# A change to a kernel

A Trainium2 kernel in raw Bass for eight cores. Each change is traced through the code before it is run; then its result is given, and at the end why.

## The inputs

From the reference program:

~~~python
kernel_name = 'mk_hybrid_d1_jaxref_r8_ad1b65'
~~~

The reference program's inputs, by name, type and shape, before any split over the cores:

~~~text
L0_attn_a_x: float32 [4, 1024, 128]
L0_attn_a_w_qkv: float32 [384, 128]
L0_attn_a_b_qkv: float32 [384]
L0_attn_a_w_o: float32 [128, 128]
L0_attn_a_b_o: float32 [128]
L0_attn_b_Wq: float32 [128, 128]
L0_attn_b_bq: float32 [128]
L0_attn_b_Wk: float32 [128, 128]
L0_attn_b_bk: float32 [128]
L0_attn_b_Wv: float32 [128, 128]
L0_attn_b_bv: float32 [128]
L0_attn_b_Wo: float32 [128, 128]
L0_attn_b_bo: float32 [128]
L0_ffn_Wg: float32 [8, 128]
L0_ffn_W1: float32 [8, 352, 128]
L0_ffn_W2: float32 [8, 352, 128]
L0_ffn_W3: float32 [8, 128, 352]
~~~

## The kernel

This version passes the check below. Parts that the changes do not touch are left out, as marked.

~~~python
from contextlib import ExitStack
import concourse.bass as bass
from concourse import mybir
F32 = mybir.dt.float32
F32R = mybir.dt.float32r
I32 = mybir.dt.int32
U32 = mybir.dt.uint32
ALU = mybir.AluOpType
ACT = mybir.ActivationFunctionType
AX_X = mybir.AxisListType.X
CORES = 8
P = 128
B, N, D = 4, 1024, 128
SHARE = CORES // B
OWN = N // SHARE
TILES, OWN_TILES = N // P, OWN // P
E, HID, TOP = 8, 352, 2
# ... lines 18 to 21 left out
CT = 4
CHUNK = CT * P
HID_PARTS = -(-HID // P)
HID_PAD = HID_PARTS * P
# ... lines 26 to 29 left out
MAX_SLOTS = slots(TILES)
EVEN_SLOTS = MAX_SLOTS + MAX_SLOTS % 2
HID_RING = 3
GH = 4
GROUPS = NB // GH
STRIP = P // GH
# ... lines 36 to 38 left out
SCALE = float(DB) ** -0.5
# ... lines 40 to 42 left out
    def sb(self, name, shape, dt=F32):
        return self.ctx.enter_context(self.nc.sbuf_tensor(name, shape, dt))
    def sem(self, name):
        return self.ctx.enter_context(self.nc.semaphore(name))
# ... lines 47 to 56 left out
    for count in shape:
        n *= count
    return n
class Pack:
# ... lines 61 to 63 left out
    def __getitem__(self, name):
        at = 0
# ... lines 66 to 75 left out
class Steps:
    def __init__(self, eng, sem):
        self.eng, self.sem, self.n = eng, sem, 0
    def did(self, ins):
        ins.then_inc(self.sem, 1)
        self.n += 1
        return self.n
    def wait(self, n):
        self.eng.wait_ge(self.sem, n)
# ... lines 85 to 87 left out
    def sb(self, name, shape, dt=F32):
        return self.ctx.enter_context(self.nc.sbuf_tensor(f"{self.tag}_{name}", shape, dt))
    def psum(self, name, shape):
        return self.ctx.enter_context(self.nc.psum_tensor(f"{self.tag}_{name}", shape, F32))
    def sem(self, name):
        return self.c.sem(f"{self.tag}_{name}")
def keep_warm(nc, dst, src, count):
    for _ in range(count):
        nc.tensor.matmul(dst, src[:, 0:P], src, start=True, stop=True)
class Norm:
    def __init__(self, nc, c, tag, tiles, by_pool=False):
# ... lines 99 to 111 left out
    def variances(self, own, tiles):
        nc = self.nc
        own.wait(own.n)
        for t in tiles:
            done = own.did(nc.vector.bn_aggr(self.moments[:, t, :], self.stats[:, t, :]))
        own.wait(done)
        at = slice(tiles[0], tiles[-1] + 1)
        nc.vector.tensor_scalar(self.std[:, at], self.moments[:, at, 1], EPS, None, ALU.add).then_inc(self.var_ready, 1)
    def root_by_pool(self, pool, tiles, count):
        at = slice(tiles[0], tiles[-1] + 1)
        pool.wait_ge(self.var_ready, count)
        self.nc.gpsimd.tensor_tensor(self.std[:, at], self.std[:, at], self.c.minus_half[:, at], ALU.pow).then_inc(self.std_ready, 1)
    def root(self, act, tiles, count):
        at = slice(tiles[0], tiles[-1] + 1)
        act.wait_ge(self.var_ready, count)
        self.nc.scalar.activation(self.std[:, at], self.std[:, at], ACT.Sqrt).then_inc(self.std_ready, 1)
    def invert(self, dve, own, tiles, count):
        at = slice(tiles[0], tiles[-1] + 1)
        dve.wait_ge(self.std_ready, count)
        if self.by_pool:
            return
        own.wait(own.did(self.nc.vector.reciprocal(self.std[:, at], self.std[:, at])))
    def invert_for_scalar(self, dve, own, tiles, count, ready):
        at = slice(tiles[0], tiles[-1] + 1)
        self.invert(dve, own, tiles, count)
        self.nc.vector.scalar_tensor_tensor(out=self.shift[:, at], in0=self.moments[:, at, 0], scalar=-1.0, in1=self.std[:, at],
                                            op0=ALU.mult, op1=ALU.mult).then_inc(ready, 1)
    def apply_by_scalar(self, dst, t):
        return self.nc.scalar.activation(dst, self.c.x[:, t, :], ACT.Identity, bias=self.shift[:, t:t + 1],
                                         scale=self.std[:, t:t + 1])
# ... lines 142 to 144 left out
class Padded:
# ... lines 146 to 148 left out
        def sb(name, shape, dt=F32):
            return ctx.enter_context(nc.sbuf_tensor(name, shape, dt))
        self.k_pad = [[sb(f"k_pad{u}_{h}", [P, N], F32R) for h in range(GH)] for u in range(2)]
        self.v_all = sb("v_all", [P, TILES, NB, STRIP])
        self.hid = [sb(f"hid{u}", [P, HID_PAD]) for u in range(HID_RING)]
    def zero(self, done):
        for hid in self.hid:
            self.nc.gpsimd.memset(hid[:, HID:], 0.0).then_inc(done, 1)
        for pads in self.k_pad:
            for pad in pads:
                self.nc.gpsimd.memset(pad[:].bitcast(F32), 0.0).then_inc(done, 1)
        half = TILES // 2
        for a in (0, half):
            self.nc.gpsimd.memset(self.v_all[:, a:a + half], 0.0).then_inc(done, 1)
def attention_a(nc, c, io, padded, norm, next_norm):
    HALVES = ((0, CT), (CT, TILES))
    with ExitStack() as ctx:
# ... lines 166 to 170 left out
        xnt = s.sb("xnt", [P, N])
# ... lines 172 to 176 left out
        warm = s.sb("warm", [P, CHUNK])
# ... lines 178 to 181 left out
        p_y = [s.psum(f"p_y{u}", [P, CT, D]) for u in range(2)]
        x_in = [s.sem(f"x_in{u}") for u in range(2)]
        first_here = s.sem("first_here")
# ... lines 185 to 201 left out
        later_in = s.sem("later_in")
# ... lines 203 to 207 left out
        def _(sp):
            sp.dma_start(c.x[:, 0:CT, :], io["x"][:, 0:CT, :]).then_inc(x_in[0], 16)
            sp.dma_start(first_in.all[:], io["pack_first"]).then_inc(first_here, 16)
            sp.dma_start(c.x[:, CT:, :], io["x"][:, CT:, :]).then_inc(x_in[1], 16)
            sp.dma_start(fold_in.all[:], io["pack_fold"]).then_inc(fold_here, 16)
            sp.dma_start(c.pack_r.all[:], io["pack_r"]).then_inc(later_in, 16)
            for e in range(0, E, E // 4):
                at = slice(e, e + E // 4)
                sp.dma_start(c.w_in[:, at], io["w_in"][:, at]).then_inc(later_in, 16)
            for e in range(0, E, E // 2):
# ... lines 218 to 224 stand in the diff
            padded.zero(zeroed)
        @block.scalar
        def _(act):
            act.wait_ge(warmed, 1)
            nc.scalar.activation(rooted[:], warm[:, 0:1], ACT.Sqrt)
            for u, (lo, hi) in enumerate(HALVES):
                norm.root(act, range(lo, hi), u + 1)
            for u, (lo, hi) in enumerate(HALVES):
                act.wait_ge(xt_ready, u + 1)
                nc.scalar.activation(xnt[:, lo * P:hi * P], p_t[u][:], ACT.Copy).then_inc(xnt_ready, 1)
            act.wait_ge(vkwo_ready, 1)
            nc.scalar.activation(vk_wo[:], p_fold[:, 1], ACT.Copy).then_inc(vkwo_copied, 1)
            act.wait_ge(fold_ready, 1)
            nc.scalar.activation(fold[:], p_fold[:, 2], ACT.Copy).then_inc(fold_copied, 1)
# ... lines 239 to 242 left out
            next_norm.root(act, range(CT, TILES), 2)
        @block.vector
        def _(dve):
            own = Steps(dve, own_step)
            nc.vector.memset(warm[:], 1.0).then_inc(warmed, 1)
            for u, (lo, hi) in enumerate(HALVES):
                dve.wait_ge(x_in[u], 16)
                norm.statistics(own, range(lo, hi))
            for u, (lo, hi) in enumerate(HALVES):
                norm.invert(dve, own, range(lo, hi), u + 1)
                for t in range(lo, hi):
                    last = norm.apply(xn[:, t, :], t)
                last.then_inc(xn_ready, 1)
            dve.wait_ge(first_here, 16)
            for n in range(TILES):
# ... lines 258 to 260 left out
                nc.vector.tensor_tensor(kv[n % 4][:], p_kv[n % 2][:, 0:2 * D], bkv, ALU.add).then_inc(kv_copied, 1)
            dve.wait_ge(fold_here, 16)
            dve.wait_ge(vk_ready, TILES)
            nc.vector.tensor_tensor(vk[:], p_fold[:, 0], mask, ALU.mult).then_inc(vk_masked, 1)
            dve.wait_ge(fold_copied, 1)
            nc.vector.tensor_tensor(bias[:], p_fold[:, 3], bo, ALU.add).then_inc(biased, 1)
# ... lines 267 to 270 left out
            for u, (lo, hi) in enumerate(HALVES):
                dve.wait_ge(y_ready, u + 1)
                own.wait(own.n)
                nc.vector.tensor_tensor(c.x[:, lo:hi, :], c.x[:, lo:hi, :], p_y[u][:], ALU.add).then_inc(x_done, 1)
# ... lines 275 to 279 left out
        def _(pe):
            def vk_of(n):
                pe.wait_ge(kv_copied, n + 1)
                nc.tensor.matmul(p_fold[:, 0], kv[n % 4][:, D:2 * D], kv[n % 4][:, 0:D],
                                 start=n == 0, stop=n == TILES - 1).then_inc(vk_ready, 1)
            pe.wait_ge(warmed, 1)
            keep_warm(nc, p_y[0][:].rearrange("p t d -> p (t d)"), warm[:], WARM_FIRST)
            pe.wait_ge(first_here, 16)
            for u, (lo, hi) in enumerate(HALVES):
                pe.wait_ge(xn_ready, u + 1)
                for t in range(lo, hi):
                    last = nc.tensor.transpose(p_t[u][:, (t - lo) * P:(t - lo + 1) * P], xn[:, t, :], c.ident)
                last.then_inc(xt_ready, 1)
            for n in range(TILES):
# ... lines 294 to 296 left out
                nc.tensor.matmul(p_kv[n % 2][:, 0:2 * D], xnt[:, n * P:(n + 1) * P], wkv,
# ... lines 298 to 300 left out
            vk_of(TILES - 1)
# ... lines 302 to 308 left out
            for u, (lo, hi) in enumerate(HALVES):
                for t in range(lo, hi):
                    last = nc.tensor.matmul(p_y[u][:, t - lo, :], xnt[:, t * P:(t + 1) * P], fold[:], start=True, stop=True)
                last.then_inc(y_ready, 1)
            keep_warm(nc, p_t[0][:], xnt[:, 0:CHUNK], WARM_LAST)
def feed_forward(nc, c, padded, tag, T, norm, next_norm=None, out=None):
    S = slots(T)
    ROWS = TOP * T * P
    HALF = T // 2
    HALVES = ((0, HALF), (HALF, T))
# ... lines 319 to 336 stand in the diff
        best_atf = s.sb("best_atf", [P, T, TOP])
        onehot = s.sb("onehot", [P, T, TOP, E])
        chosen = s.sb("chosen", [P, E, PITCH], F32R)
        running = s.sb("running", [P, E, PITCH], F32R)
        keep = s.sb("keep", [P, E, PITCH])
        before, ones = s.sb("before", [P, P], F32R), s.sb("ones", [P, P], F32R)
        padded_count = s.sb("padded_count", [P, E + 1])
        minus_round = s.sb("minus_round", [P, E + 1])
        bases = s.sb("bases", [P, E + 1])
        place_of = s.sb("place_of", [P, T, E])
        placed = s.sb("placed", [P, T, TOP, E])
        place = s.sb("place", [P, T, TOP])
        code = s.sb("code", [P, T, TOP])
        minus_low = s.sb("minus_low", [P, T, TOP])
# ... lines 351 to 357 stand in the diff
        expert = s.sb("expert", [1, S], I32)
# ... lines 359 to 370 stand in the diff
        xnt_copied = sem("xnt_copied")
        scores_ready = sem("scores_ready")
        consts_ready = sem("consts_ready")
        chosen_ready = sem("chosen_ready")
        rank_ready = sem("rank_ready")
        item_ready = sem("item_ready")
        table_ready = sem("table_ready")
        index_ready = sem("index_ready")
        expert_ready = sem("expert_ready")
        x_stored = sem("x_stored")
        gathered = [sem(f"gathered{u}") for u in range(AHEAD + 2)]
        both_ready = sem("both_ready")
        silu_done = sem("silu_done")
        mult_done = sem("mult_done")
# ... lines 385 to 393 stand in the diff
        def turns(j):
            hidden, x = 0 <= j - HID_LAG < S, 0 <= j + XT_LEAD < S
# ... lines 396 to 401 stand in the diff
            for u, (lo, hi) in enumerate(HALVES):
# ... lines 403 to 414 stand in the diff
        def _(pool):
# ... lines 416 to 424 stand in the diff
                gather(j)
# ... lines 426 to 438 stand in the diff
            nc.scalar.activation(ones[:], c.pack_r["ones"], ACT.Copy).then_inc(consts_ready, 1)
            for u, (lo, hi) in enumerate(HALVES):
                act.wait_ge(xnt_ready, u + 1)
                nc.scalar.activation(xnt[:, lo * P:hi * P], p_xnt[u][:, 0:HALF * P], ACT.Copy).then_inc(xnt_copied, 1)
            nc.scalar.activation(silu_warm[:], c.ident[:, 0:1], ACT.Silu)
            for j in STEPS:
                if 0 <= j < S:
# ... lines 446 to 454 stand in the diff
                    next_norm.root(act, range(lo, hi), u + 1)
                    if u == 0:
                        for t in range(lo, hi):
                            if t == lo:
                                act.wait_ge(next_shifted, 1)
                            next_norm.apply_by_scalar(c.xn[:, t, :], t)
        @block.vector
        def _(dve):
            own = Steps(dve, own_step)
            def then(ins):
                own.wait(own.did(ins))
            own.did(nc.vector.memset(minus_round[:], -ROUND))
            own.did(nc.vector.memset(padded_count[:, 0:1], ROUND))
            own.did(nc.vector.memset(chosen[:].bitcast(F32), 0.0))
            ones_set = own.did(nc.vector.memset(keep[:], 1.0))
            own.wait(ones_set)
            own.did(nc.vector.memset(keep[:, :, 0:1], 0.0))
            norm.invert(dve, own, range(HALF, T), 2)
            for t in range(HALF, T):
                norm.apply(c.xn[:, t, :], t).then_inc(xn_ready, 1)
            for u, (lo, hi) in enumerate(HALVES):
                score = p_score[u][:, 0:HALF * E].rearrange("p (t e) -> p t e", t=HALF)
                dve.wait_ge(scores_ready, u + 1)
                for t in range(lo, hi):
                    last = own.did(nc.vector.max(best[:, t, :], score[:, t - lo, :]))
                own.wait(last)
                for t in range(lo, hi):
                    own.did(nc.vector.max_index(best_at[:, t, :], best[:, t, :], score[:, t - lo, :]))
            own.wait(own.n)
            then(nc.vector.tensor_copy(best_atf[:], best_at[:, :, 0:TOP]))
            then(nc.vector.tensor_tensor(onehot[:], c.iota.unsqueeze(1).unsqueeze(1).broadcast_to([P, T, TOP, E]),
                                         best_atf[:].unsqueeze(3).broadcast_to([P, T, TOP, E]), ALU.is_equal))
# ... lines 487 to 492 stand in the diff
            then(nc.vector.tensor_tensor_scan(bases[:], padded_count[:], minus_round[:], 0.0, ALU.add, ALU.add))
            then(nc.vector.tensor_tensor(place_of[:], rank[:, 0:T, :], bases[:, 0:E].unsqueeze(1).broadcast_to([P, T, E]), ALU.add))
            then(nc.vector.tensor_tensor(placed[:], onehot[:], place_of[:].unsqueeze(2).broadcast_to([P, T, TOP, E]), ALU.mult))
            then(nc.vector.tensor_reduce(place[:], placed[:], axis=AX_X, op=ALU.add))
            then(nc.vector.tensor_scalar(code[:], place[:], -(P - 1) / 2.0, ROUND, ALU.add, ALU.add))
            then(nc.vector.scalar_tensor_tensor(out=minus_low[:], in0=code[:], scalar=-ROUND, in1=place[:], op0=ALU.add, op1=ALU.subtract))
            items = code[:].rearrange("p t k -> p (t k)")
            then(nc.vector.tensor_tensor(in_slot[:], c.pack_r["slot_code"][:, 0:CODES].unsqueeze(1).broadcast_to([P, ITEMS, CODES]),
                                         items.unsqueeze(2).broadcast_to([P, ITEMS, CODES]), ALU.is_equal))
            own.did(nc.vector.tensor_tensor(
                slot_value[:], in_slot[:], rows.rearrange("p t k -> p (t k)").unsqueeze(2).broadcast_to([P, ITEMS, CODES]), ALU.mult))
            own.wait(own.n)
            low = minus_low[:].rearrange("p t k -> p (t k)")
# ... lines 506 to 549 stand in the diff
                        pe.wait_ge(xn_ready, t - lo + 1)
                    last = nc.tensor.transpose(p_xnt[u][:, (t - lo) * P:(t - lo + 1) * P], c.xn[:, t, :], c.ident)
                last.then_inc(xnt_ready, 1)
            for u, (lo, hi) in enumerate(HALVES):
                pe.wait_ge(xnt_copied, u + 1)
                for t in range(lo, hi):
# ... lines 556 to 584 stand in the diff
                hidden, x = turns(j)
                if hidden:
                    pe.wait_ge(mult_done, j - HID_LAG + 1)
                    if j >= S:
                        pe.wait_ge(turn_copied, turned_at(j - 2))
                    for n in range(HID_PARTS):
                        last = nc.tensor.transpose(p_turn[j % 2][:, n * P:(n + 1) * P], hid[(j - HID_LAG) % HID_RING][:, n * P:(n + 1) * P], c.ident)
                if x:
                    nxt = j + XT_LEAD
                    pe.wait_ge(gathered[nxt % len(gathered)], 16 * (nxt // len(gathered) + 1))
                    last = nc.tensor.transpose(p_turn[j % 2][:, HID_PAD:HID_PAD + P], x_slot[:, nxt, :], c.ident)
# ... lines 596 to 610 stand in the diff
    UNITS = GROUPS * OWN_TILES // UT
    HALF = N // 2
    PAIR = HALF // UQ
    PAIRS = TILES // PAIR
    SLOTS = GH * PAIRS
    LEAD = 7
    TWICE_AT = (1, 3, 5, 7, 9, 11)
    RING = 3
    O_COPY_AT, O_T_AT, O_AT = 2, 4, 5
    PASS_1 = {(0, i): [LEAD + i] for i in range(SLOTS - LEAD + 1)}
# ... lines 621 to 627 left out
    MAX_T_AT = [at + (1 if step == 0 else 3) for step, at in enumerate(MAX_AT)]
    ADD_MAX_AT = [at + (1 if step == 0 else 4) for step, at in enumerate(MAX_AT)]
    OUT_T_AT, OUT_COPY_AT, OUT_AT, OUT_ADD_AT = 8, 9, 11, 12
    assert UT * GH * 2 == SLOTS and RING * 2 < 8
    with ExitStack() as ctx:
        s = Stage(nc, c, ctx, tag)
        sem = s.sem
        whole = [s.sb(f"whole{u}", [P, HALF]) for u in range(2)]
        xn = c.xn
        xnt = [s.sb(f"xnt{u}", [P, HALF]) for u in range(2)]
# ... lines 638 to 640 left out
        low = [s.sb(f"low{n}", [P, HALF], F32R) for n in range(2)]
# ... lines 642 to 650 left out
        bank = [s.psum(f"bank{n}", [P, HALF]) for n in range(8)]
# ... lines 652 to 696 left out
        x_added = sem("x_added")
# ... lines 698 to 704 left out
        def late(step, slot, after=0):
# ... lines 706 to 725 left out
        def own_strip(h, half):
            at = slice(half * HALF, (half + 1) * HALF)
# ... lines 728 to 733 left out
        def _(sp):
            for g in range(1, GROUPS):
                sp.wait_ge(pool_stack_ready, len(PARTS) * g)
                if g >= 2:
                    sp.wait_ge(st_ready, (g - 1) * SLOTS * OWN_TILES // UT)
                for h in range(GH):
                    sp.dma_start(k_pad[g % 2][h][strip(h), :].bitcast(F32), k_st[g % 2][strip(h), :].bitcast(F32)).then_inc(alone_in[g], 16)
            sp.wait_ge(alone_in[GROUPS - 1], 16 * GH)
        @block.gpsimd
        def _(pool):
# ... lines 744 to 746 left out
            for n in range(FIRST, len(PROJ)):
# ... lines 748 to 755 left out
                nc.gpsimd.tensor_tensor(stack_of(n), whole[n % 2][:], low[n % 2][:].bitcast(F32),
                                        ALU.subtract).then_inc(pool_stack_ready, 1)
                if n == len(PROJ) - 1:
                    own = c.x[:, 0:OWN_TILES, :]
                    pool.wait_ge(bias_copied, 1)
                    nc.gpsimd.tensor_tensor(own, own, bias[:].unsqueeze(1).broadcast_to([P, OWN_TILES, D]),
                                            ALU.add).then_inc(biased, 1)
# ... lines 763 to 765 left out
        def _(act):
            def copy_xt(u):
                act.wait_ge(xt_ready, u + 1)
                nc.scalar.activation(xnt[u][:], bank[3 + u][:], ACT.Copy).then_inc(xnt_ready, 1)
            def alone_of(half):
                act.wait_ge(stack_ready, 2 + half)
                for h in padded.BY_SCALAR:
                    dst, src = own_strip(h, half)
                    nc.scalar.activation(dst, src, ACT.Copy).then_inc(scalar_alone, 1)
            def low_of(n):
# ... lines 776 to 782 left out
                nc.scalar.activation(low[n % 2][:], proj_bank(n)[:], ACT.Identity, bias=low_bias, scale=low_rows).then_inc(low_ready, 1)
# ... lines 784 to 787 left out
            def copy_v(u):
                act.wait_ge(v_ready, u + 1)
                act.wait_ge(ones_ready, 1)
                nc.scalar.activation(v_all[:, u * CT:(u + 1) * CT, :, 0:DB],
                                     bank[3 + u][:].rearrange("p (t h d) -> p t h d", t=CT, h=NB), ACT.Copy).then_inc(v_copied, 1)
            def exp(n):
# ... lines 794 to 796 left out
                nc.scalar.activation(prob[n % (2 * GH)][:].rearrange("p a q -> p (a q)"), e_bank(n)[:], ACT.Exp,
                                     scale=SCALE).then_inc(exp_done, 1)
            def copy_o(n):
# ... lines 800 to 802 left out
                nc.scalar.activation(o_t[n % 2][:], p_o[:, 0:UQ], ACT.Copy).then_inc(o_copied, 1)
            def copy_nat_t(n, src):
                act.wait_ge(nat_t_ready, n + 1)
                nc.scalar.activation(o_nat_t[n][:], src[:, 0:UQ], ACT.Copy).then_inc(nat_t_copied, 1)
# ... lines 807 to 833 left out
        def _(dve):
            own = Steps(dve, own_step)
            def stack(n):
# ... lines 837 to 839 left out
                nc.vector.scalar_tensor_tensor(out=stack_of(n), in0=proj_bank(n)[:], scalar=by_row, in1=low[n % 2][:].bitcast(F32),
                                               op0=ALU.add, op1=ALU.subtract).then_inc(stack_ready, 1)
# ... lines 842 to 849 left out
            def negate_max(u):
# ... lines 851 to 853 left out
                own.wait(own.n)
                own.did(nc.vector.tensor_scalar(rows[:, :, :, MAX_ROW].bitcast(F32R), unit_max[:], -1.0, None, ALU.mult))
                own.wait(own.n)
                nc.vector.scalar_tensor_tensor(out=rows[:, :, :, MAX_ROW + 1].bitcast(F32R), in0=unit_max[:], scalar=-1.0,
                                               in1=rows[:, :, :, MAX_ROW], op0=ALU.mult, op1=ALU.subtract).then_inc(m_ready, 1)
            def add_max(u):
                g, at = unit(u)
                dve.wait_ge(mt_ready, u + 1)
                queries = q_st[g][:, at:at + UQ]
                nc.vector.tensor_tensor(queries, p_m[:, 0:UQ], queries.bitcast(F32), ALU.add).then_inc(qm_ready, 1)
            def scale_output(u):
                g, at = unit(u)
# ... lines 866 to 868 left out
                own.wait(own.n)
                dst = o_nat[:, at // P:at // P + UT, g * GH * DB:(g + 1) * GH * DB].rearrange("p t (h d) -> p t h d", h=GH)
                nc.vector.tensor_tensor(dst, heads[:, :, :, 0:DB], inv_den[:].unsqueeze(3).broadcast_to([P, UT, GH, DB]),
                                        ALU.mult).then_inc(o_done, 1)
            def add_y(n, src):
                dve.wait_ge(y_ready, n + 1)
                tiles = range(n * UT, (n + 1) * UT)
                at = slice(tiles[0], tiles[-1] + 1)
                nc.vector.tensor_tensor(c.x[:, at, :], c.x[:, at, :], src[:, 0:UQ].rearrange("p (t d) -> p t d", t=UT),
                                        ALU.add).then_inc(x_added, 1)
                dve.wait_ge(x_added, n + 1)
                next_norm.statistics(own, tiles)
            norm.invert(dve, own, range(CT, TILES), 2)
            for t in range(CT, TILES):
                last = norm.apply(xn[:, t, :], t)
            last.then_inc(xn_ready, 1)
# ... lines 885 to 894 left out
            nc.vector.tensor_tensor(bias[:], p_m[:, 0:D], c.pack_b["bo_b"], ALU.add).then_inc(bias_copied, 1)
# ... lines 896 to 914 left out
        def _(pe):
            def transposes(u):
                if u:
                    pe.wait_ge(xn_ready, 1)
                for t in range(CT):
                    last = nc.tensor.transpose(bank[3 + u][:, t * P:(t + 1) * P], xn[:, u * CT + t, :], c.ident)
                last.then_inc(xt_ready, 1)
            def project(n):
# ... lines 923 to 939 left out
                nc.tensor.matmul(proj_bank(n)[:], w[:, g, :], xnt[half][:], start=True, stop=True).then_inc(proj_ready, 1)
            def values(u):
                pe.wait_ge(xnt_ready, u + 1)
                for t in range(CT):
                    last = nc.tensor.matmul(bank[3 + u][:, t * P:(t + 1) * P], xnt[u][:, t * P:(t + 1) * P], c.pack_b["wv_b"],
                                            start=True, stop=True)
                last.then_inc(v_ready, 1)
# ... lines 947 to 949 left out
            def scores(n):
                u, t, h, half = tile_of(n)
                g, at = unit(u)
# ... lines 953 to 959 left out
                nc.tensor.matmul(p_s[n % RING][:], q_st[g][:, at + t * P:at + (t + 1) * P],
                                 k_pad[g % 2][h][:, half * HALF:(half + 1) * HALF], start=True, stop=True).then_inc(s_ready, 1)
            def transpose_max(u):
# ... lines 963 to 967 left out
                for t in range(UT):
                    last = nc.tensor.transpose(p_m[:, t * P:(t + 1) * P], neg_max[u % 2][:, t].rearrange("p h r -> p (h r)"), c.ident)
                last.then_inc(mt_ready, 1)
            def scores_t(n):
                u, i = n // SLOTS, n % SLOTS
                g, at = unit(u)
# ... lines 974 to 980 left out
                for a in range(PAIR):
                    first = (pair * PAIR + a) * P
                    last = nc.tensor.matmul(e_bank(n)[:, a * UQ:(a + 1) * UQ], k_pad[g % 2][h][:, first:first + P],
                                            q_st[g][:, at:at + UQ], start=True, stop=True)
                last.then_inc(st_ready, 1)
            def output(u, pair):
# ... lines 987 to 990 left out
                for a in range(PAIR):
                    blk = pair * PAIR + a
                    for h in range(GH):
                        last = nc.tensor.matmul(p_o[STRIP * h:STRIP * (h + 1), 0:UQ], v_all[:, blk, g * GH + h, :],
                                                prob[pair % 2 * GH + h][:, a, :], start=blk == 0, stop=blk == TILES - 1)
                last.then_inc(pv_done, 1)
            def transpose_output(u):
                pe.wait_ge(o_copied, u + 1)
                if u == UNITS - 1:
                    pe.wait_ge(x_added, 1)
                pe.wait_ge(qm_ready, min(u + 2, UNITS))
                pe.wait_ge(whole_ready, max(n for n, at in LATE.items() if at < (u + 2, O_T_AT)) - FIRST + 1)
                for t in range(UT):
                    last = nc.tensor.transpose(p_m[:, t * P:(t + 1) * P], o_t[u % 2][:, t * P:(t + 1) * P], c.ident)
                last.then_inc(ot_ready, 1)
            def transpose_nat(n, dst):
                pe.wait_ge(o_done, UNITS - 1 + n)
                for t in range(UT):
                    last = nc.tensor.transpose(dst[:, t * P:(t + 1) * P], o_nat[:, n * UT + t, :], c.ident)
                last.then_inc(nat_t_ready, 1)
            def project_out(n, dst):
                pe.wait_ge(nat_t_copied, n + 1)
                for t in range(UT):
                    last = nc.tensor.matmul(dst[:, t * D:(t + 1) * D], o_nat_t[n][:, t * P:(t + 1) * P], c.pack_b["wo_b"],
                                            start=True, stop=True)
                last.then_inc(y_ready, 1)
# ... lines 1017 to 1050 left out
            keep_warm(nc, p_e[0][:], q_st[0][:], WARM_LAST)
            transpose_output(UNITS - 1)
            keep_warm(nc, p_e[0][:], q_st[0][:], WARM_LAST)
            transpose_nat(1, p_s[2])
            keep_warm(nc, p_e[0][:], q_st[0][:], WARM_LAST)
            project_out(1, p_s[0])
            keep_warm(nc, p_e[0][:], q_st[0][:], 2 * WARM_LAST)
def program(nc, io, out):
    with ExitStack() as ctx:
        c = Chip(nc, ctx)
        c.x = c.sb("x", [P, TILES, D])
        c.xn = c.sb("xn", [P, TILES, D])
        c.minus_half = c.sb("minus_half", [P, OWN_TILES])
# ... lines 1064 to 1071 stand in the diff
            attention_a(nc, c, io, padded, norms[0], norms[1])
            feed_forward(nc, c, padded, "f1", TILES, norms[1], norms[2])
            softmax_attention(nc, c, "s", norms[2], norms[3], padded)
            feed_forward(nc, c, padded, "f2", OWN_TILES, norms[3], out=out)
def layouts(a):
    import numpy as np
    g = {k: np.asarray(v) for k, v in a.items()}
    w_qkv, b_qkv = g["L0_attn_a_w_qkv"], g["L0_attn_a_b_qkv"]
    wo_a = g["L0_attn_a_w_o"].T.reshape(NA, D // NA, D).transpose(1, 0, 2).reshape(D, D)
    w_in = np.stack([g["L0_ffn_W1"].transpose(2, 0, 1), g["L0_ffn_W2"].transpose(2, 0, 1)], 2)
    w_out = np.zeros((E, HID_PAD, D), np.float32)
    w_out[:, :HID] = g["L0_ffn_W3"].transpose(0, 2, 1)
    w_out = w_out.reshape(E, HID_PARTS, P, D).transpose(2, 0, 1, 3)
# ... lines 1085 to 1091 stand in the diff
    for keys, (name, low) in enumerate((("q", Q_LOW), ("k", K_LOW))):
        w = g[f"L0_attn_b_W{name}"].reshape(D, GROUPS, GH, DB)
        b = g[f"L0_attn_b_b{name}"].reshape(GROUPS, GH, DB)
        for n in range(SPLITS):
            w_b[keys, :, :, :, n * DB:(n + 1) * DB] = w
            bias[keys, 0, :, :, n * DB:(n + 1) * DB] = b
        rows = slice(low * DB, (low + 1) * DB)
        bias[keys, 1, :, :, rows] = b
        low_rows[:, rows, keys] = 1.0
    bias[1, 0, :, :, MAX_ROW:MAX_ROW + MAX_PARTS] = 1.0
    shared = {
        "wkv_a": w_qkv[D:].T, "wq_a": w_qkv[:D], "wo_a": wo_a,
        "bkv_a": np.broadcast_to(b_qkv[D:], (P, 2 * D)), "bq_a": np.broadcast_to(b_qkv[:D, None], (D, P)),
        "bo_a": np.broadcast_to(g["L0_attn_a_b_o"], (P, D)),
        "head_mask": (np.arange(P)[:, None] % NA == np.arange(P)[None, :] % NA).astype(np.float32),
        "ident": np.eye(P, dtype=np.float32),
# ... lines 1108 to 1111 left out
        "bv_b": np.broadcast_to(g["L0_attn_b_bv"][:, None], (D, P)),
        "wo_b": g["L0_attn_b_Wo"],
        "bo_b": np.broadcast_to(g["L0_attn_b_bo"], (P, D)),
        "wg": g["L0_ffn_Wg"].T,
        "w_in": w_in, "w_out": w_out,
        "iota": np.broadcast_to(np.arange(E, dtype=np.float32), (P, E)),
        "before": (token[:, None] < token[None, :]).astype(np.float32),
        "ones": np.ones((P, P), np.float32),
# ... lines 1120 to 1124 left out
    for pack, parts in PACKS.items():
# ... lines 1126 to 1128 left out
    for core in range(CORES):
# ... lines 1130 to 1134 left out
def kernel(**inputs):
# ... lines 1136 to 1145 left out
    parts = [r.results[core]["out"].transpose(1, 0, 2).reshape(OWN, D) for core in range(CORES)]
    return np.concatenate(parts).reshape(B, N, D)
~~~

## The check

Each version is built for the chip and then run in the instruction-level simulator with its race detector on. The run must end, and the outputs must be finite and agree with the reference within bounds. A version can fail by a data race, a semaphore race, a deadlock, NaN or inf, wrong values, a read of memory that it has not written, or a refusal by the build. The simulator fills memory that was never written with NaN and refuses most reads of bytes that still belong to an earlier tile.

## Change 1, to the kernel above

~~~diff
--- before.py
+++ after.py
@@ -218,7 +218,9 @@
                 at = slice(e, e + E // 2)
                 sp.dma_start(c.w_out[:, at], io["w_out"][:, at]).then_inc(later_in, 16)
             sp.dma_start(c.pack_b.all[:], io["pack_b"]).then_inc(later_in, 16)
-            sp.wait_ge(later_in, 16 * 8)
+            sp.wait_ge(first_here, 16)
+            sp.dma_start(c.x_rows[0:1, :], c.ident[0:1, 0:D]).then_inc(later_in, 16)
+            sp.wait_ge(later_in, 16 * 9)
         @block.gpsimd
         def _(pool):
             nc.gpsimd.memset(c.minus_half[:], -0.5).then_inc(zeroed, 1)
@@ -319,18 +321,21 @@
     ITEMS = T * TOP
     CODES = S + S % 2
     AHEAD = 6
-    WARM_RANK, WARM_TABLE, WARM_GATHER = 1, 1, 3
+    WARM_RANK, WARM_TABLE, WARM_GATHER = 1, 2, 1
     PITCH = T + 2
     GROUP = 4
-    XT_LEAD, HID_LAG, DOWN_LAG = 2, 2, 4
-    STEPS = range(-XT_LEAD, S + DOWN_LAG)
+    XT_LEAD, HID_LAG, DOWN_LAG, SUM_LAG = 1, 1, 2, 3
+    SUM_RING = 3
+    SUM_COLS = min(T * P, 512)
+    SUMS = T * P // SUM_COLS
+    STEPS = range(-XT_LEAD, S + SUM_LAG)
     with ExitStack() as ctx:
         s = Stage(nc, c, ctx, tag)
         sem = s.sem
         first = T == TILES
         rows = c.pack_r["rows1" if first else "rows2"]
-        x_rows, y_rows = c.x_rows[0:T * P, :], c.y_rows
-        x_table = x_rows.rearrange("(p t) d -> p t d", t=T)
+        x_rows = c.x_rows[0:1 + T * P, :]
+        x_table = x_rows[1:, :].rearrange("(p t) d -> p t d", t=T)
         xnt = s.sb("xnt", [P, T * P])
         best = s.sb("best", [P, T, 8])
         best_at = s.sb("best_at", [P, T, 8], U32)
@@ -351,7 +356,14 @@
         in_slot = s.sb("in_slot", [P, ITEMS, CODES])
         slot_value = s.sb("slot_value", [P, ITEMS, CODES], F32R)
         at_row = s.sb("at_row", [P, ITEMS, P], F32R)
-        place_index = s.sb("place_index", [P, TOP, T], I32)
+        weight_parts = s.sb("weight_parts", [P, 2, ITEMS], F32R)
+        slot_weight = s.sb("slot_weight", [P, ITEMS, 2, CODES], F32R)
+        token_at = s.sb("token_at", [P, CODES])
+        weight_at = s.sb("weight_at", [P, CODES])
+        token_codes = s.sb("token_codes", [P, T * P])
+        spread = [s.sb(f"spread{u}", [P, T * P], F32R) for u in range(SUM_RING)]
+        y_parts = [s.sb(f"y_parts{u}", [P, 2, D], F32R) for u in range(SUM_RING)]
+        y_sum = [s.sb(f"y_sum{u}", [P, HALF * P]) for u in range(2)]
         x_index = s.sb("x_index", [P, CODES], I32)
         ended = s.sb("ended", [1, S, E - 1])
         experts_over = s.sb("experts_over", [1, S])
@@ -359,12 +371,14 @@
         x_slot = s.sb("x_slot", [P, S, D])
         hid = padded.hid
         turned = [s.sb(f"turned{u}", [P, HID_PAD + P]) for u in range(3)]
-        y_slot = s.sb("y_slot", [P, S, D])
-        y_in = [s.sb(f"y_in{u}", [P, TOP, HALF, D]) for u in range(2)]
         silu_warm = s.sb("silu_warm", [P, 1])
         bank = [s.psum(f"bank{n}", [P, 512]) for n in range(8)]
         p_xnt, p_score, p_rank, p_table = bank[0:2], bank[2:4], bank[4], bank[5]
-        p_gate, p_up, p_turn, p_y = bank[0:2], bank[2:4], bank[4:6], bank[6:8]
+        p_weight = bank[6]
+        p_gate, p_up, p_turn = bank[0:2], bank[2:4], bank[4:6]
+        p_y = [bank[2 + u][:, HID_PAD:HID_PAD + D] for u in range(2)]
+        p_sum = [bank[6 + u][:, 0:SUM_COLS] for u in range(SUMS)]
+        p_back = bank[0:2]
         own_step = sem("own_step")
         xn_ready = sem("xn_ready")
         xnt_ready = sem("xnt_ready")
@@ -385,9 +399,16 @@
         turn_ready = sem("turn_ready")
         turn_copied = sem("turn_copied")
         y_ready = sem("y_ready")
-        y_copied = sem("y_copied")
-        y_stored = sem("y_stored")
-        y_here = [sem(f"y_here{u}") for u in range(2)]
+        codes_ready = sem("codes_ready")
+        weights_ready = sem("weights_ready")
+        weight_table_ready = sem("weight_table_ready")
+        weight_at_ready = sem("weight_at_ready")
+        high_done = sem("high_done")
+        low_done = sem("low_done")
+        spread_done = sem("spread_done")
+        summed = sem("summed")
+        sum_copied = [sem(f"sum_copied{u}") for u in range(2)]
+        back_ready = sem("back_ready")
         x_added = sem("x_added")
         next_shifted = sem("next_shifted")
         stored = sem("stored")
@@ -396,6 +417,9 @@
             return hidden, x
         def turned_at(j):
             return j + XT_LEAD + 1
+        def sum_half(u):
+            first = u * HALF * P
+            return p_sum[first // SUM_COLS][:, first % SUM_COLS:first % SUM_COLS + HALF * P]
         block = ctx.enter_context(nc.Block())
         @block.sync
         def _(sp):
@@ -403,12 +427,9 @@
                 if u:
                     sp.wait_ge(xn_ready, HALF)
                 sp.dma_start(x_table[:, lo:hi], c.xn[:, lo:hi, :]).then_inc(x_stored, 16)
-            for j in range(S):
-                sp.wait_ge(y_copied, j + 1)
-                sp.dma_start(y_rows[j * P:(j + 1) * P, :], y_slot[:, j, :]).then_inc(y_stored, 16)
             if out is not None:
                 for u, (lo, hi) in enumerate(HALVES):
-                    sp.wait_ge(x_added, (u + 1) * HALF)
+                    sp.wait_ge(x_added, u + 1)
                     sp.dma_start(out[:, lo:hi, :], c.x[:, lo:hi, :]).then_inc(stored, 16)
                 sp.wait_ge(stored, 32)
         @block.gpsimd
@@ -416,9 +437,9 @@
             def gather(j):
                 nc.gpsimd.indirect_dma_start(x_slot[:, j, :], None, x_rows,
                                              bass.IndirectOffsetOnAxis(ap=x_index[:, j:j + 1].bitcast(U32), axis=0)).then_inc(gathered[j % len(gathered)], 16)
-            def fetch(u, k, t):
-                nc.gpsimd.indirect_dma_start(y_in[u][:, k, t - HALVES[u][0], :], None, y_rows[0:S * P, :],
-                                             bass.IndirectOffsetOnAxis(ap=place_index[:, k, t:t + 1].bitcast(U32), axis=0)).then_inc(y_here[u], 16)
+            for t in range(T):
+                nc.gpsimd.tensor_scalar(token_codes[:, t * P:(t + 1) * P], c.pack_r["minus_iota"], -float(T), float(t + 1),
+                                        ALU.mult, ALU.add).then_inc(codes_ready, 1)
             pool.wait_ge(x_stored, 32)
             pool.wait_ge(index_ready, 1)
             for j in range(AHEAD):
@@ -426,13 +447,8 @@
             for j in range(S):
                 if j + AHEAD < S:
                     if j:
-                        pool.wait_ge(y_copied, j)
+                        pool.wait_ge(high_done, j)
                     gather(j + AHEAD)
-            pool.wait_ge(y_stored, 16 * S)
-            for u, (lo, hi) in enumerate(HALVES):
-                for t in range(lo, hi):
-                    for k in range(TOP):
-                        fetch(u, k, t)
         @block.scalar
         def _(act):
             nc.scalar.activation(before[:], c.pack_r["before"], ACT.Copy).then_inc(consts_ready, 1)
@@ -446,9 +462,16 @@
                     act.wait_ge(both_ready, j + 1)
                     nc.scalar.activation(hid[j % HID_RING][:, 0:HID], p_gate[j % 2][:, 0:HID], ACT.Silu).then_inc(silu_done, 1)
                 done = j - DOWN_LAG
-                if done >= 0:
+                if 0 <= done < S:
+                    if done == 0:
+                        act.wait_ge(weight_at_ready, 1)
                     act.wait_ge(y_ready, done + 1)
-                    nc.scalar.activation(y_slot[:, done, :], p_y[done % 2][:, 0:D], ACT.Copy).then_inc(y_copied, 1)
+                    if done >= SUM_RING:
+                        act.wait_ge(summed, done - SUM_RING + 1)
+                    nc.scalar.activation(y_parts[done % SUM_RING][:, 0, :], p_y[done % 2], ACT.Copy,
+                                         scale=weight_at[:, done:done + 1]).then_inc(high_done, 1)
+            act.wait_ge(summed, S)
+            nc.scalar.activation(y_sum[0][:], sum_half(0), ACT.Copy).then_inc(sum_copied[0], 1)
             if next_norm is not None:
                 nc.scalar.activation(silu_warm[:], c.ident[:, 0:1], ACT.Sqrt)
                 for u, (lo, hi) in enumerate(HALVES):
@@ -487,6 +510,10 @@
             then(nc.vector.tensor_tensor(chosen[:, :, 1:T + 1].rearrange("p e t -> p t e"), onehot[:, :, 0, :], onehot[:, :, 1, :], ALU.add))
             nc.vector.tensor_tensor_scan(running[:].rearrange("p e t -> p (e t)"), keep[:].rearrange("p e t -> p (e t)"),
                                          chosen[:].bitcast(F32).rearrange("p e t -> p (e t)"), 0.0, ALU.mult, ALU.add).then_inc(chosen_ready, 1)
+            weights = best[:, :, 0:TOP]
+            high, low = (weight_parts[:, n, :].rearrange("p (t k) -> p t k", k=TOP) for n in range(2))
+            then(nc.vector.tensor_copy(high, weights))
+            own.did(nc.vector.tensor_tensor(low, weights, high.bitcast(F32), ALU.subtract))
             dve.wait_ge(rank_ready, 1)
             rank = p_rank[:, 0:E * PITCH].rearrange("p (e t) -> p t e", e=E)
             then(nc.vector.tensor_scalar(padded_count[:, 1:], rank[:, T, :], (P - 1) / 2.0, ROUND, ALU.add, ALU.add))
@@ -506,44 +533,59 @@
             for n in range(0, ITEMS, GROUP):
                 nc.vector.tensor_tensor(at_row[:, n:n + GROUP, :], c.pack_r["minus_iota"].unsqueeze(1).broadcast_to([P, GROUP, P]),
                                         low[:, n:n + GROUP].unsqueeze(2).broadcast_to([P, GROUP, P]), ALU.is_equal).then_inc(item_ready, 1)
+            for n in range(2):
+                nc.vector.tensor_tensor(slot_weight[:, :, n, :], in_slot[:],
+                                        weight_parts[:, n, :].bitcast(F32).unsqueeze(2).broadcast_to([P, ITEMS, CODES]),
+                                        ALU.mult).then_inc(weights_ready, 1)
             dve.wait_ge(table_ready, 1)
             nc.vector.tensor_copy(x_index[:], p_table[:, 0:CODES]).then_inc(index_ready, 1)
-            own.did(nc.vector.tensor_copy(place_index[:].rearrange("p k t -> p t k"), place[:]))
             then(nc.vector.tensor_tensor(ended[:], bases[0:1, 1:E].unsqueeze(1).broadcast_to([1, S, E - 1]),
                                          c.pack_r["slot_at"][0:1, 0:S].unsqueeze(2).broadcast_to([1, S, E - 1]), ALU.is_le))
             then(nc.vector.tensor_reduce(experts_over[:], ended[:], axis=AX_X, op=ALU.add))
             nc.vector.tensor_copy(expert[:], experts_over[:]).then_inc(expert_ready, 1)
+            own.did(nc.vector.tensor_copy(token_at[:], p_table[:, 0:CODES]))
+            dve.wait_ge(weight_table_ready, 1)
+            then(nc.vector.tensor_copy(weight_at[:], p_weight[:, 0:CODES]))
+            nc.vector.tensor_tensor(weight_at[:], weight_at[:], p_weight[:, CODES:2 * CODES], ALU.add).then_inc(weight_at_ready, 1)
+            dve.wait_ge(codes_ready, T)
+            dve.wait_ge(weight_at_ready, 1)
             for j in STEPS:
-                if 0 <= j < S:
-                    dve.wait_ge(silu_done, j + 1)
-                    h = hid[j % HID_RING][:, 0:HID]
-                    nc.vector.tensor_tensor(h, h, p_up[j % 2][:, 0:HID], ALU.mult).then_inc(mult_done, 1)
+                nxt = j - 1
+                if 0 <= nxt < S:
+                    if nxt >= SUM_RING:
+                        dve.wait_ge(summed, nxt - SUM_RING + 1)
+                    nc.vector.tensor_scalar(spread[nxt % SUM_RING][:], token_codes[:], token_at[:, nxt:nxt + 1], None,
+                                            ALU.is_equal).then_inc(spread_done, 1)
                 hidden, x = turns(j)
                 if hidden or x:
                     dve.wait_ge(turn_ready, turned_at(j))
                     at = slice(0 if hidden else HID_PAD, HID_PAD + P if x else HID_PAD)
                     nc.vector.tensor_copy(turned[j % 3][:, at], p_turn[j % 2][:, at]).then_inc(turn_copied, 1)
-            for u, (lo, hi) in enumerate(HALVES):
-                dve.wait_ge(y_here[u], 16 * TOP * HALF)
-                for k in range(TOP):
-                    if k:
-                        own.wait(own.n)
-                    for t in range(lo, hi):
-                        done = nc.vector.scalar_tensor_tensor(out=c.x[:, t, :], in0=y_in[u][:, k, t - lo, :], scalar=best[:, t, k:k + 1],
-                                                              in1=c.x[:, t, :], op0=ALU.mult, op1=ALU.add)
-                        if k:
-                            done.then_inc(x_added, 1)
-                        else:
-                            own.did(done)
+                if 0 <= j < S:
+                    dve.wait_ge(silu_done, j + 1)
+                    h = hid[j % HID_RING][:, 0:HID]
+                    nc.vector.tensor_tensor(h, h, p_up[j % 2][:, 0:HID], ALU.mult).then_inc(mult_done, 1)
+                done = j - DOWN_LAG
+                if 0 <= done < S:
+                    dve.wait_ge(high_done, done + 1)
+                    parts = y_parts[done % SUM_RING]
+                    nc.vector.scalar_tensor_tensor(out=parts[:, 1, :], in0=p_y[done % 2], scalar=weight_at[:, done:done + 1],
+                                                   in1=parts[:, 0, :].bitcast(F32), op0=ALU.mult, op1=ALU.subtract).then_inc(low_done, 1)
+            dve.wait_ge(summed, S)
+            nc.vector.tensor_copy(y_sum[1][:], sum_half(1)).then_inc(sum_copied[1], 1)
+            for u, (lo, hi) in enumerate(HALVES):
+                dve.wait_ge(back_ready, u + 1)
+                nc.vector.tensor_tensor(c.x[:, lo:hi, :], c.x[:, lo:hi, :], p_back[u][:, 0:HALF * P].rearrange("p (t d) -> p t d", d=D),
+                                        ALU.add).then_inc(x_added, 1)
                 if next_norm is not None:
                     if u:
                         next_norm.invert_for_scalar(dve, own, range(0, HALF), 1, next_shifted)
-                    dve.wait_ge(x_added, (u + 1) * HALF)
+                    dve.wait_ge(x_added, u + 1)
                     next_norm.statistics(own, range(lo, hi))
         @block.tensor
         def _(pe):
             def warm(count):
-                keep_warm(nc, p_y[1][:], xnt[:, 0:CHUNK], count)
+                keep_warm(nc, p_turn[1][:], xnt[:, 0:CHUNK], count)
             for u, (lo, hi) in enumerate(HALVES):
                 for t in range(lo, hi):
                     if u:
@@ -556,29 +598,34 @@
                     last = nc.tensor.matmul(p_score[u][:, (t - lo) * E:(t - lo + 1) * E], xnt[:, t * P:(t + 1) * P], c.pack_r["wg"],
                                             start=True, stop=True)
                 last.then_inc(scores_ready, 1)
-            warm(WARM_RANK)
+            keep_warm(nc, bank[7][:], xnt[:, 0:CHUNK], WARM_RANK)
             pe.wait_ge(consts_ready, 2)
             pe.wait_ge(chosen_ready, 1)
             nc.tensor.matmul(p_rank[:, 0:E * PITCH], ones[:], running[:].rearrange("p e t -> p (e t)"),
                              start=True, stop=False, skip_group_check=True)
             nc.tensor.matmul(p_rank[:, 0:E * PITCH].rearrange("p (e t) -> p e t", e=E)[:, :, 0:T], before[:], chosen[:, :, 1:T + 1],
                              start=False, stop=True, skip_group_check=True).then_inc(rank_ready, 1)
-            warm(WARM_TABLE)
+            keep_warm(nc, bank[7][:], xnt[:, 0:CHUNK], WARM_TABLE)
             for n in range(ITEMS):
                 if n % GROUP == 0:
                     pe.wait_ge(item_ready, n // GROUP + 1)
                 last = nc.tensor.matmul(p_table[:, 0:CODES], at_row[:, n, :], slot_value[:, n, :], start=n == 0, stop=n == ITEMS - 1)
             last.then_inc(table_ready, 1)
-            warm(WARM_GATHER)
+            pe.wait_ge(weights_ready, 2)
+            for n in range(ITEMS):
+                last = nc.tensor.matmul(p_weight[:, 0:2 * CODES], at_row[:, n, :], slot_weight[:, n].rearrange("p a s -> p (a s)"),
+                                        start=n == 0, stop=n == ITEMS - 1)
+            last.then_inc(weight_table_ready, 1)
+            keep_warm(nc, bank[7][:], xnt[:, 0:CHUNK], WARM_GATHER)
             pe.wait_ge(expert_ready, 1)
             experts = {}
             for j in STEPS:
                 if 0 <= j < S:
                     experts[j] = pe.value_load(expert[0:1, j:j + 1], min_val=0, max_val=E - 1)
                     pe.wait_ge(turn_copied, turned_at(j - XT_LEAD))
+                    if j >= 2:
+                        pe.wait_ge(mult_done, j - 1)
                     for n, bank_of in enumerate((p_gate, p_up)):
-                        if j >= 2 and n == 0:
-                            pe.wait_ge(mult_done, j - 1)
                         last = nc.tensor.matmul(bank_of[j % 2][:, 0:HID], turned[(j - XT_LEAD) % 3][:, HID_PAD:],
                                                 c.w_in[:, bass.ds(experts[j], 1), n, :].rearrange("p a h -> p (a h)"), start=True, stop=True)
                     last.then_inc(both_ready, 1)
@@ -596,15 +643,30 @@
                 if hidden or x:
                     last.then_inc(turn_ready, 1)
                 done = j - DOWN_LAG
-                if done >= 0:
+                if 0 <= done < S:
                     pe.wait_ge(turn_copied, turned_at(done + HID_LAG))
                     if done >= 2:
-                        pe.wait_ge(y_copied, done - 1)
+                        pe.wait_ge(low_done, done - 1)
                     for n in range(HID_PARTS):
-                        last = nc.tensor.matmul(p_y[done % 2][:, 0:D], turned[(done + HID_LAG) % 3][:, n * P:(n + 1) * P],
+                        last = nc.tensor.matmul(p_y[done % 2], turned[(done + HID_LAG) % 3][:, n * P:(n + 1) * P],
                                                 c.w_out[:, bass.ds(experts[done], 1), n, :].rearrange("p a d -> p (a d)"),
                                                 start=n == 0, stop=n == HID_PARTS - 1)
                     last.then_inc(y_ready, 1)
+                added = j - SUM_LAG
+                if added >= 0:
+                    pe.wait_ge(spread_done, added + 1)
+                    pe.wait_ge(low_done, added + 1)
+                    for n in range(2):
+                        for m in range(SUMS):
+                            last = nc.tensor.matmul(p_sum[m], y_parts[added % SUM_RING][:, n, :],
+                                                    spread[added % SUM_RING][:, m * SUM_COLS:(m + 1) * SUM_COLS],
+                                                    start=added == 0 and n == 0, stop=added == S - 1 and n == 1)
+                    last.then_inc(summed, 1)
+            for u, (lo, hi) in enumerate(HALVES):
+                pe.wait_ge(sum_copied[u], 1)
+                for t in range(lo, hi):
+                    last = nc.tensor.transpose(p_back[u][:, (t - lo) * P:(t - lo + 1) * P], y_sum[u][:, (t - lo) * P:(t - lo + 1) * P], c.ident)
+                last.then_inc(back_ready, 1)
 def softmax_attention(nc, c, tag, norm, next_norm, padded):
     UT = 2
     UQ = UT * P
@@ -1064,8 +1126,7 @@
         c.pack_first, c.pack_fold, c.pack_r, c.pack_b = (Pack(ctx, nc, name) for name in PACKS)
         c.ident, c.iota = c.pack_first["ident"], c.pack_r["iota"]
         c.w_in, c.w_out = c.sb("w_in", [P, E, 2, HID]), c.sb("w_out", [P, E, HID_PARTS, D])
-        c.x_rows = nc.dram_tensor("x_rows", (TILES * P, D), F32, kind="Internal").ap()
-        c.y_rows = nc.dram_tensor("y_rows", (MAX_SLOTS * P, D), F32, kind="Internal").ap()
+        c.x_rows = nc.dram_tensor("x_rows", (1 + TILES * P, D), F32, kind="Internal").ap()
         norms = [Norm(nc, c, f"n{n}", TILES) for n in range(3)] + [Norm(nc, c, "n3", OWN_TILES, by_pool=True)]
         with ExitStack() as kept:
             padded = Padded(nc, c, kept)
@@ -1085,7 +1146,7 @@
     token = np.arange(P, dtype=np.float32)
     def row_codes(tiles):
         k, t = np.zeros((1, 1, TOP), np.int32), np.arange(tiles)[None, :, None]
-        return (k + token[:, None, None] * tiles + t).astype(np.float32)
+        return (k + token[:, None, None] * tiles + t + 1).astype(np.float32)
     w_b = np.zeros((2, P, GROUPS, GH, STRIP), np.float32)
     bias = np.zeros((2, 2, GROUPS, GH, STRIP), np.float32)
     low_rows = np.zeros((GH, STRIP, 2), np.float32)
~~~

### Trace

1. The diff by hunk.
- Attention sync queue: waits `first_here`, copies `c.ident` row 0 to `x_rows` row 0, `later_in` total 9.
- Constants: XT_LEAD 1, HID_LAG 1, DOWN_LAG 2, SUM_LAG 3, SUM_RING 3. `x_rows` is one row longer.
- SBUF: `place_index`, `y_slot`, `y_in` go. `weight_parts`, `slot_weight`, `token_at`, `weight_at`, `token_codes`, `spread`, `y_parts`, `y_sum` come.
- PSUM: `p_y` moves from banks 6, 7 to columns 384:512 of banks 2, 3, beside `p_up`. `p_sum` takes banks 6, 7, `p_weight` bank 6, `p_back` banks 0, 1.
- Semaphores: `y_copied`, `y_stored`, `y_here` go; eleven names come.
- Sync, Pool, ACT, DVE, PE: stores and fetches of y go; a weighted sum through matmul comes, with transposes back.
- Host: row codes gain 1.

2. Is row 0 written before a gather? `later_in` receives pack_r 1, w_in 4, w_out 2, pack_b 1 and the new copy 1, so 9 × 16. The source is loaded, since `sp.wait_ge(first_here, 16)` stands in front. The final wait sees the full count before the stage ends. An empty slot sums to code 0 and reads finite row 0.

3. Do indices agree? `row_codes` gives token*T + t + 1. `x_table = x_rows[1:, :]` puts that token at that row. `token_codes` is minus_iota × −T + t + 1 = q*T + t + 1. They match, and code 0 matches no column, so a dummy slot adds nothing. The largest code, 1024, is a power of two, and 1023 needs ten bits.

4. Weights. `high` is rounded into F32R, then `low = weights - high`; `then` orders the pair. Matmuls over ITEMS give 2*CODES columns; DVE copies one half and adds the other, with one PSUM input per instruction. `weight_at_ready` is incremented by the add and waited on by ACT and DVE. That closes the weights.

5. `token_at`. DVE issues `nc.vector.tensor_copy(x_index...)` with `index_ready`, then `expert_ready`, and only afterwards `own.did(nc.vector.tensor_copy(token_at[:], p_table[:, 0:CODES]))`. `p_table` is bank 5. What holds PE off bank 5? At j = -1, `x` is true, and PE writes `p_turn[-1 % 2]` = bank 5, columns 384:512. Its waits are `expert_ready` and `gathered[0]`. The gather depends on `index_ready` and `x_stored`. None of these follows the `token_at` read. The bytes are disjoint, but the bank and the partitions are the same. The Trainium skill's page "PSUM — Partial Sum Buffer" says that two engines on one bank and quadrant at once collide even at disjoint columns. In practice the gather takes long, so this overlap is possible rather than likely, yet nothing orders it.

6. Ring of `turned`, 3 buffers. DVE writes `turned[j % 3]` after turn_ready(j), which PE raises after its step j-1 reads of turned j-2. Turned j-3 was last read at PE step j-2. Closed.

7. Rings of `spread` and `y_parts`. DVE at step 4 writes spread 3 after `summed >= 1`; PE adds slot 0 at step 3. That step needs low_done 1, which DVE raises at step 2. Step j of DVE needs summed j-3, from PE step j-1, which needs mult_done j-1 and low_done j-3, both from earlier DVE steps. No cycle. At the end `added` reaches S-1 and `summed` reaches S.

8. `hid` and gate. ACT writes `hid[j % 3]` after both_ready(j); the transposes of hid j-3 were at PE step j-2. Gate bank j%2 is rewritten after mult_done j-1, which follows silu j-2. Hidden transposes for j = S wait turn_copied of j-2. Sound.

9. Now `p_y` beside `p_up`. Take j = 2, with bank 2 holding up(2) in 0:352. PE step 2: matmuls gate(2), up(2), both_ready 3; then hidden transposes after mult_done 2, turn_ready 4; then done = 0: `pe.wait_ge(turn_copied, turned_at(1))` = 3, and three matmuls into `p_y[0]`, bank 2, columns 384:512. DVE step 2: wait turn_ready 4, copy turned(2), wait silu_done 3, then `tensor_tensor(h, h, p_up[0]...)`, a read of bank 2.

10. Does a wait order that read against the y matmuls? PE holds mult_done 2, meaning slots 0 and 1; the read is slot 2. turn_copied 3 is the copy of step 1. In the other direction DVE needs turn_ready 4, raised before the y matmuls, and silu_done 3. Neither side waits for the other. So a PE write and a DVE read of one bank are unordered, and the DVE turn copy lasts about as long as the three matmuls. A middle step, j = 10, has the same shape: mult_done 10 covers slots 0 to 9, while up(10) and y(8) share bank 2.

11. ACT beside it: at step 2 ACT issues silu(2), then reads `p_y[0]` after y_ready 1 with `high_done`. DVE mult(2) reads bank 2 on silu_done 3. Both are reads in one bank by two engines, and nothing orders them either. The same page counts read against read as a collision.

12. Is y data itself safe from up's start? up(j) with start=True clears bank j%2 bits after y(j-4) was finished and read, since the add of j-4 at PE step j-1 waited low_done j-3. Values survive in program order.

13. Final sums. For T = 8, halves 0 and 1 lie in banks 6 and 7. For T = 4, SUM_COLS = 512 and SUMS = 1, so `sum_half(0)` and `sum_half(1)` are columns 0:256 and 256:512 of bank 6. ACT copies the first and DVE the second, each after only `summed >= S`. Another pair in one bank, ready at the same moment.

14. The rest. `p_back` banks 0, 1 are written after the copies, when gate reads are over. `x_added` now counts 1 per half, and the waits use u + 1. `warm` still targets `p_turn[1]`; its printed calls are replaced. SBUF growth is modest against the buffers removed, and its total cannot be formed from the printed lines. Semaphore reuse of `gathered` stays eight apart, with high_done behind it.

15. Weighing. Arithmetic, rings and waits on bytes hold. The faults are bank sharing: `token_at` in bank 5 first, then y against up in banks 2 and 3 on every step from j = 2, then bank 6 at the end of f2. The second has no ordering in any direction and is likely to overlap. The forecast is a PSUM bank conflict, reported as a data race; the doubt is whether disjoint columns of a bank count for the checker.

Verdict before the run: it fails with a data race (chance of passing: 30 in 100).

### Result

The version failed with a data race.

~~~text
PsumBankConflict: PSUM bank conflict (core 0): PE WRITE(f1_bank5) and the earlier DVE READ(f1_bank5) both use PSUM bank 5, partitions 0-31, and nothing orders them: the earlier instruction is DVE instruction #115 and engine PE is only synchronized with DVE instructions through #114.
Prior Instruction I-619 : DVE TensorCopy out=[dt.float32@f1_token_at_set:[[24, 128], [1, 24]]] in=[dt.float32@f1_bank5_set:[[512, 128], [1, 24]]]  update:S[f1_own_step]++1
Current Instruction I-916 :  PE Matmult wait:S[f1_gathered0]>=16 out=[dt.float32@f1_bank5_set+384:[[512, 128], [1, 128]]] in=[dt.float32@pack_first_set:[[640, 128], [1, 128]], dt.float32@f1_x_slot_set:[[2944, 128], [1, 128]]] start_tensor_calc=True stop_tensor_calc=True is_transpose=True tile_size=(128, 128) tile_position=(0, 0)  update:S[f1_turn_ready]++1
~~~

## Trying a fix

Step 5 found it: DVE #115 is the `token_at` read of `f1_bank5`; `expert_ready`, at #114, precedes it. It must precede that increment. Steps 10, 11 and 13 name the siblings: y against `p_up`, and the two `sum_half` copies in f2; both are mended too.

~~~diff
--- before.py
+++ after.py
@@ -377,5 +377,5 @@
         p_weight = bank[6]
         p_gate, p_up, p_turn = bank[0:2], bank[2:4], bank[4:6]
-        p_y = [bank[2 + u][:, HID_PAD:HID_PAD + D] for u in range(2)]
+        p_y = [bank[3 - u][:, HID_PAD:HID_PAD + D] for u in range(2)]
         p_sum = [bank[6 + u][:, 0:SUM_COLS] for u in range(SUMS)]
         p_back = bank[0:2]
@@ -540,9 +540,9 @@
             dve.wait_ge(table_ready, 1)
             nc.vector.tensor_copy(x_index[:], p_table[:, 0:CODES]).then_inc(index_ready, 1)
+            own.did(nc.vector.tensor_copy(token_at[:], p_table[:, 0:CODES]))
             then(nc.vector.tensor_tensor(ended[:], bases[0:1, 1:E].unsqueeze(1).broadcast_to([1, S, E - 1]),
                                          c.pack_r["slot_at"][0:1, 0:S].unsqueeze(2).broadcast_to([1, S, E - 1]), ALU.is_le))
             then(nc.vector.tensor_reduce(experts_over[:], ended[:], axis=AX_X, op=ALU.add))
             nc.vector.tensor_copy(expert[:], experts_over[:]).then_inc(expert_ready, 1)
-            own.did(nc.vector.tensor_copy(token_at[:], p_table[:, 0:CODES]))
             dve.wait_ge(weight_table_ready, 1)
             then(nc.vector.tensor_copy(weight_at[:], p_weight[:, 0:CODES]))
@@ -573,4 +573,5 @@
                                                    in1=parts[:, 0, :].bitcast(F32), op0=ALU.mult, op1=ALU.subtract).then_inc(low_done, 1)
             dve.wait_ge(summed, S)
+            dve.wait_ge(sum_copied[0], 1)
             nc.vector.tensor_copy(y_sum[1][:], sum_half(1)).then_inc(sum_copied[1], 1)
             for u, (lo, hi) in enumerate(HALVES):
@@ -626,4 +627,6 @@
                     if j >= 2:
                         pe.wait_ge(mult_done, j - 1)
+                    if j >= 3:
+                        pe.wait_ge(low_done, j - 2)
                     for n, bank_of in enumerate((p_gate, p_up)):
                         last = nc.tensor.matmul(bank_of[j % 2][:, 0:HID], turned[(j - XT_LEAD) % 3][:, HID_PAD:],
~~~

The `token_at` read now precedes `expert_ready`. With y(j-2) in the bank of up(j-1), `mult_done` j already covers the earlier read, and `low_done` j-2 guards up(j). That count comes from DVE step j-1, so no cycle forms. `sum_copied[0]` orders the last copies. No space is added. A further bank pair or a numeric fault hidden so far remains the main risk. Chance of passing: 84 in 100.

The patched version passed the check.

The run confirms that the patched version passes the check; it was not run on a chip. The patch cures the reported pair by order. The hunks for y and `sum_half` were tested only together with it, so neither is proven alone. "It must precede that increment" is too strong: a PE wait on `weight_at_ready` before the loop would also serve. The patch gives up overlap between the two `y_sum` copies, in f1 too, where their banks differ.

## Why change 1 failed

The deciding rule is that two engines may not use one bank and quadrant at once, even at disjoint columns. It stands in the Trainium skill's PSUM page, and the check applies it.

The earlier passing kernel also transposed into that bank at j = -1, but its only `p_table` read, the `x_index` copy, carried `index_ready`, which the gather awaited.

On a chip an overlap would be a real collision, which the skill page says corrupts reads. The gather's latency makes this pair's overlap unlikely (not run).

The trace in hindsight. Step 5 decided it. It called the overlap "possible rather than likely", which concerns chip timing; the detector needs only the missing order.

Step 14, "SBUF growth is modest", holds for f1: with S = 23 (stride 2944 / 128) and CODES = 24, the new buffers take 26,944 bytes per partition and the removed ones 20,032, so the named buffers grow by 6,912. Step 1 miscounts the new semaphores: ten names come, and they make eleven semaphores because `sum_copied` is a pair.

Step 14 also says that `warm` still targets `p_turn[1]`; before the change it targeted `p_y[1]`, bank 7, and the change moves it to `p_turn[1]`, bank 5.

Step 10's equal durations are a guess, and step 3 rests on the left-out `minus_iota`.

The result settles that disjoint columns count. The failing run did not reach the y against up pairs (steps 9 to 11) or the shared bank 6 in f2 (step 13). The patched version orders both, so no run reported either of them.

To carry over. When a new PSUM read is added after the semaphore increments that release a bank's next user, check that this user waits, directly or through other waits, for the read itself or for something ordered after it. Compare by bank and 32-partition quadrant rather than by columns.
